# A change to a kernel

A Trainium2 kernel in Tile for eight cores. Each change is traced through the code before it is run; then its result is given, and at the end why.

## The inputs

From the reference program:

~~~python
kernel_name = 'mk_seq_postln_d2_jaxref_r8_8f603c'
~~~

The reference program's inputs, by name, type and shape, before any split over the cores:

~~~text
L0_attn_hidden_states: bfloat16 [16, 256, 128]
L0_attn_q_a: bfloat16 [16, 128, 64]
L0_attn_q_b: bfloat16 [16, 64, 8]
L0_attn_k_a: bfloat16 [16, 128, 64]
L0_attn_k_b: bfloat16 [16, 64, 8]
L0_attn_v_w: bfloat16 [128, 128]
L0_attn_v_b: bfloat16 [128]
L0_attn_o_w: bfloat16 [128, 128]
L0_attn_o_b: bfloat16 [128]
L0_ffn_w1_w: bfloat16 [512, 128]
L0_ffn_w1_s: bfloat16 [512]
L0_ffn_w2_w: bfloat16 [512, 128]
L0_ffn_w2_s: bfloat16 [512]
L0_ffn_h1_w: bfloat16 [512, 512]
L0_ffn_h1_s: bfloat16 [512]
L0_ffn_h2_w: bfloat16 [512, 512]
L0_ffn_h2_s: bfloat16 [512]
L0_ffn_w3_w: bfloat16 [128, 512]
L0_ffn_w3_s: bfloat16 [128]
L1_attn_W_qkv: bfloat16 [128, 384]
L1_attn_b_qkv: bfloat16 [384]
L1_attn_W_out: bfloat16 [128, 128]
L1_attn_b_out: bfloat16 [128]
L1_ffn_gate_W: bfloat16 [8, 128]
L1_ffn_gate_b: bfloat16 [8]
L1_ffn_wi_W: bfloat16 [512, 128]
L1_ffn_wi_b: bfloat16 [512]
L1_ffn_wo_W: bfloat16 [128, 512]
L1_ffn_wo_b: bfloat16 [128]
L1_ffn_lora_A: bfloat16 [8, 4, 128]
L1_ffn_lora_B: bfloat16 [8, 512, 4]
~~~

## The kernel

This version passes the check below. Lines that stand in the diff are not repeated here, as marked.

~~~python
from contextlib import ExitStack
from concourse import bass, mybir
# ... lines 3 to 8 stand in the diff
H = 16
P = 128
def input_shard_spec():
    return {"L0_attn_hidden_states": (("core_a", "core_b", "hbm"), None, None)}
def kernel(tc, ins, outs):
# ... lines 14 to 79 stand in the diff
        mhalf = const.tile([P, 2], F32, name="mhalf")
# ... lines 81 to 184 stand in the diff
            vo = va[:, :, :, 0:8]
            vi = pv[:].rearrange("p b (h e) -> p b h e", h=H)
            for b in range(2):
                if l == 0:
                    nc.vector.tensor_copy(out=vo[:, b], in_=vi[:, b])
# ... lines 190 to 203 stand in the diff
                    nc.tensor.matmul(out=sc[:, b, 0:256], lhsT=km[rs, i, 0:128], rhs=q[rs, :], start=True, stop=True)
                    if l == 0:
                        nc.tensor.matmul(out=sc[:, b, 256:384], lhsT=km[rs, i, 128:256], rhs=q[rs, 128:256],
                                         start=True, stop=True)
# ... lines 208 to 219 stand in the diff
                        nc.tensor.matmul(out=po[:, 0, h, :], lhsT=pr[:, b, 0:128], rhs=va[:, 0, h, :],
                                         start=True, stop=True)
                        nc.tensor.matmul(out=po[:, 1, h, :], lhsT=pr[:, b, 128:256], rhs=va[:, 0, h, :],
                                         start=True, stop=False)
                        nc.tensor.matmul(out=po[:, 1, h, :], lhsT=pr[:, b, 256:384], rhs=va[:, 1, h, :],
                                         start=False, stop=True)
                    else:
                        for qb in range(2):
                            for kb in range(2):
# ... lines 229 to 315 stand in the diff
            for b in range(2):
# ... lines 317 to 366 stand in the diff
~~~

## The check

Each version is built for the chip and then run in the instruction-level simulator with its race detector on. The run must end, and the outputs must be finite and agree with the reference within bounds. A version can fail by a data race, a semaphore race, a deadlock, NaN or inf, wrong values, a read of memory that it has not written, or a refusal by the build. The simulator fills memory that was never written with NaN and refuses most reads of bytes that still belong to an earlier tile. Tile gives a tile its slot at its first write; tiles of one tag take their slots in the order in which the code first writes them, while other ready work may be reordered; a deadlock over slots is found when the kernel is built.

## Change 1, to the kernel above

~~~diff
--- before.py
+++ after.py
@@ -3,6 +3,7 @@
 from concourse.masks import make_identity
 F32 = mybir.dt.float32
 BF = mybir.dt.bfloat16
+I32 = mybir.dt.int32
 ACT = mybir.ActivationFunctionType
 ALU = mybir.AluOpType
 AX = mybir.AxisListType
@@ -14,66 +15,83 @@
     nc = tc.nc
     out = outs[0]
     g = {k: v for k, v in ins.items()}
+    nosync = mybir.DependencyInfo(mybir.DependencyClass.NoSync, mybir.DependencyReason.DATA)
+    def after(a, b):
+        tc.add_manual_dep(a.ins, b.ins.name, nosync, reason="issue order")
     with ExitStack() as es:
         const = es.enter_context(tc.sbuf_pool(name="const", bufs=1))
-        ps = es.enter_context(tc.psum_pool(name="ps", bufs=2))
+        ps = es.enter_context(tc.psum_pool(name="ps", bufs=3))
         wk = es.enter_context(tc.sbuf_pool(name="wk", bufs=2))
+        mode = {"safe": False}
+        def ms_tile(shape, dt, name):
+            if mode["safe"]:
+                return ps.tile(shape, dt, name=name, tag="sc", bufs=2)
+            return ps.tile(shape, dt, name=name, tag="ms")
+        def po_tile():
+            if mode["safe"]:
+                return ps.tile([P, 2, H, 9], F32, name="po", tag="sc", bufs=2)
+            return ps.tile([P, 2, H, 9], F32, name="po", tag="po", bufs=1)
+        def wt(shape, dt, name, tag=None, bufs=2):
+            tag = tag or name
+            return wk.tile(shape, dt, name=name, tag=("f_" if mode["safe"] else "") + tag, bufs=bufs)
+        def sc_tile(shape, dt, name):
+            return ps.tile(shape, dt, name=name, tag="sc", bufs=2)
         x = g["L0_attn_hidden_states"]
         xf = x[:, :, :].rearrange("s t d -> (s t) d")
-        xT = const.tile([P, 512], BF, name="xT0")
-        nc.sync.dma_start_transpose(out=xT[:].rearrange("p (a t) -> p a t", a=1), in_=xf)
+        xt = const.tile([P, 4, P], BF, name="xtok")
+        nc.scalar.dma_start(out=xt[:], in_=xf.rearrange("(i p) d -> p i d", p=P))
+        def a_load(nm):
+            t = const.tile([P, 1, 1024], BF, name=nm + "aT")
+            v = g[f"L0_attn_{nm}_a"][:, :, :].rearrange("h (c par) r -> (h c) (par r)", par=2)
+            nc.sync.dma_start_transpose(out=t[:], in_=v)
+            return t
+        aT = {"k": a_load("k"), "q": a_load("q")}
+        bn = const.tile([32, 512], BF, name="bn")
+        nc.scalar.dma_start(out=bn[16:32, :], in_=g["L0_attn_k_b"][:, :, :].rearrange("h r e -> h (r e)"))
+        nc.scalar.dma_start(out=bn[0:16, :], in_=g["L0_attn_q_b"][:, :, :].rearrange("h r e -> h (r e)"))
+        vwn = const.tile([P, P], BF, name="vwn")
+        nc.scalar.dma_start(out=vwn[:], in_=g["L0_attn_v_w"][:, :])
         def load_T(name, rows, cols):
             nb = cols // 128
             t = const.tile([P, nb, rows], BF, name=name + "_T")
             nc.sync.dma_start_transpose(out=t[:], in_=g[name][:, :])
             return t
-        qa = {}
-        for nm in ("q", "k"):
-            t = const.tile([P, H, 64], BF, name=nm + "a_sb")
-            nc.scalar.dma_start(out=t[:], in_=g[f"L0_attn_{nm}_a"][:, :, :].rearrange("h d r -> d h r"))
-            qa[nm] = t
-        qbd = {}
-        for nm in ("q", "k"):
-            t = const.tile([P, 8, 16], BF, name=nm + "bd")
-            nc.vector.memset(t[:], 0.0)
-            src = g[f"L0_attn_{nm}_b"][:, :, :].rearrange("(p c) r e -> c r p e", c=2)
-            for c in range(2):
-                nc.gpsimd.dma_start(out=t[c * 64:(c + 1) * 64, :, c * 8:(c + 1) * 8], in_=src[c])
-            qbd[nm] = t
-        xt = const.tile([P, 4, P], BF, name="xtok")
-        nc.scalar.dma_start(out=xt[:], in_=xf.rearrange("(i p) d -> p i d", p=P))
-        vwT = load_T("L0_attn_v_w", 128, 128)
+        def bload(name, n):
+            t = const.tile([P, n], BF, name=name + "_b")
+            nc.sync.dma_start(out=t[:], in_=g[name][:].partition_broadcast(P))
+            return t
+        def sload(shape, src, name):
+            t = const.tile(shape, BF, name=name)
+            nc.sync.dma_start(out=t[:], in_=src)
+            return t
         owT = load_T("L0_attn_o_w", 128, 128)
+        vb0 = sload([P, 1], g["L0_attn_v_b"][:].rearrange("(p o) -> p o", o=1), "vb0")
+        ob0 = sload([1, P], g["L0_attn_o_b"][:].rearrange("(o n) -> o n", o=1), "ob0")
         w1T = load_T("L0_ffn_w1_w", 512, 128)
+        w1s = bload("L0_ffn_w1_s", 512)
         w2T = load_T("L0_ffn_w2_w", 512, 128)
+        w2s = bload("L0_ffn_w2_s", 512)
         h1T = load_T("L0_ffn_h1_w", 512, 512)
+        h1s = bload("L0_ffn_h1_s", 512)
         h2T = load_T("L0_ffn_h2_w", 512, 512)
+        h2s = bload("L0_ffn_h2_s", 512)
         w3T = load_T("L0_ffn_w3_w", 128, 512)
+        w3s = bload("L0_ffn_w3_s", 128)
+        wqkv = sload([P, 384], g["L1_attn_W_qkv"][:, :], "wqkv")
+        bq1 = sload([P, 3], g["L1_attn_b_qkv"][:].rearrange("(c p) -> p c", p=P), "bq1")
+        wout = sload([P, P], g["L1_attn_W_out"][:, :], "wout")
+        bo1 = sload([1, P], g["L1_attn_b_out"][:].rearrange("(o n) -> o n", o=1), "bo1")
         wiT = load_T("L1_ffn_wi_W", 512, 128)
         woT = load_T("L1_ffn_wo_W", 128, 512)
-        def bload(name, n):
-            t = const.tile([P, n], BF, name=name + "_b")
-            nc.gpsimd.dma_start(out=t[:], in_=g[name][:].partition_broadcast(P))
-            return t
-        w1s, w2s = bload("L0_ffn_w1_s", 512), bload("L0_ffn_w2_s", 512)
-        h1s, h2s = bload("L0_ffn_h1_s", 512), bload("L0_ffn_h2_s", 512)
-        w3s = bload("L0_ffn_w3_s", 128)
+        gw = sload([8, P], g["L1_ffn_gate_W"][:, :], "gw")
+        la = sload([32, P], g["L1_ffn_lora_A"][:, :, :].rearrange("e r d -> (e r) d"), "la")
+        lbn = sload([8, 512, 4], g["L1_ffn_lora_B"][:, :, :], "lbn")
         gbias = bload("L1_ffn_gate_b", 8)
-        wqkv = const.tile([P, 384], BF, name="wqkv")
-        nc.scalar.dma_start(out=wqkv[:], in_=g["L1_attn_W_qkv"][:, :])
-        wout = const.tile([P, P], BF, name="wout")
-        nc.scalar.dma_start(out=wout[:], in_=g["L1_attn_W_out"][:, :])
-        def col(src, name):
-            tb = const.tile([P, 1], BF, name=name + "_cb")
-            nc.gpsimd.dma_start(out=tb[:], in_=src.rearrange("(p o) -> p o", o=1))
-            return tb
-        vb0 = col(g["L0_attn_v_b"][:], "vb0")
-        bq1 = const.tile([P, 3], BF, name="bq1")
-        nc.gpsimd.dma_start(out=bq1[:], in_=g["L1_attn_b_qkv"][:].rearrange("(c p) -> p c", p=P))
-        bq1f = const.tile([P, 3], F32, name="bq1f")
-        nc.vector.tensor_copy(out=bq1f[:], in_=bq1[:])
         ident = const.tile([P, P], BF, name="ident")
         make_identity(nc, ident[:])
+        warm = const.tile([P, 1], F32, name="warm")
+        nc.vector.memset(warm[:], 0.0)
+        nc.scalar.activation(out=warm[:], in_=warm[:], func=ACT.Exp)
         mask4 = const.tile([P, 4], F32, name="mask4")
         nc.vector.tensor_reduce(out=mask4[:], in_=ident[:].rearrange("p (j i e) -> p i j e", j=4, i=4),
                                 axis=AX.XY, op=ALU.add)
@@ -81,104 +99,144 @@
         nc.vector.memset(mhalf[:], -0.5)
         ones = const.tile([P, P], BF, name="ones")
         nc.vector.memset(ones[:], 1.0)
-        wfold = {}
-        for nm in ("q", "k"):
-            aT = const.tile([P, 8, P], BF, name=nm + "aT")
-            pt = ps.tile([P, 8, P], BF, name="pt", tag="ms")
-            for p in range(8):
-                nc.tensor.transpose(out=pt[:, p, :], in_=qa[nm][:, 2 * p:2 * p + 2, :].rearrange("d h r -> d (h r)"),
-                                    identity=ident[:])
-            nc.vector.tensor_copy(out=aT[:], in_=pt[:])
-            pw = ps.tile([P, P], F32, name="pw", tag="ms")
-            for p in range(8):
-                nc.tensor.matmul(out=pw[:, p * 16:(p + 1) * 16], lhsT=aT[:, p, :], rhs=qbd[nm][:, p, :],
-                                 start=True, stop=True)
-            w = const.tile([P, P], BF, name=nm + "fold")
-            nc.scalar.copy(out=w[:], in_=pw[:])
-            wfold[nm] = w
-        def scale_w(wT, nb, n, s, mul=None):
-            for b in range(nb):
-                nc.gpsimd.tensor_tensor(out=wT[:, b, :], in0=wT[:, b, :], in1=s[:], op=ALU.mult)
-        nc.vector.tensor_scalar_mul(w2s[:], w2s[:], 0.5)
-        scale_w(w1T, 1, 512, w1s)
-        scale_w(w2T, 1, 512, w2s)
-        scale_w(h1T, 4, 512, h1s)
-        scale_w(h2T, 4, 512, h2s)
-        scale_w(w3T, 4, 128, w3s)
-        def const_row(name, bias_name, vcol=None, w=None, vscale=1.0):
-            t = const.tile([P, P], BF, name=name)
-            nc.gpsimd.memset(t[:], 0.0)
-            if vcol is None:
-                nc.gpsimd.dma_start(out=t[0:1, :], in_=g[bias_name][:].rearrange("(o n) -> o n", o=1))
-                return t
-            b = const.tile([1, P], BF, name=name + "_r")
-            nc.gpsimd.dma_start(out=b[:], in_=g[bias_name][:].rearrange("(o n) -> o n", o=1))
-            pr = ps.tile([1, P], F32, name="pr", tag="ms")
-            nc.tensor.matmul(out=pr[:], lhsT=vcol, rhs=w, start=True, stop=True)
-            nc.vector.scalar_tensor_tensor(out=t[0:1, :], in0=pr[:], scalar=vscale, in1=b[:],
-                                           op0=ALU.mult, op1=ALU.add)
-            return t
-        isE = float(1.0 / (128.0 ** 0.5))
-        c0 = const_row("c0", "L0_attn_o_b", vb0[:], owT[:, 0, :])
-        c1 = const_row("c1", "L1_attn_b_out", bq1[:, 2:3], wout[:], isE)
-        cwo = const_row("cwo", "L1_ffn_wo_b")
-        gw = const.tile([8, P], BF, name="gw")
-        nc.gpsimd.dma_start(out=gw[:], in_=g["L1_ffn_gate_W"][:, :])
-        la = const.tile([32, P], BF, name="la")
-        nc.gpsimd.dma_start(out=la[:], in_=g["L1_ffn_lora_A"][:, :, :].rearrange("e r d -> (e r) d"))
-        lbn = const.tile([8, 512, 4], BF, name="lbn")
-        nc.gpsimd.dma_start(out=lbn[:], in_=g["L1_ffn_lora_B"][:, :, :])
-        GA = const.tile([P, 40], BF, name="GA")
-        pg = ps.tile([P, 40], BF, name="pg", tag="ms")
-        nc.tensor.transpose(out=pg[:, 0:8], in_=gw[:], identity=ident[0:8, 0:8])
-        nc.tensor.transpose(out=pg[:, 8:40], in_=la[:], identity=ident[0:32, 0:32])
-        nc.vector.tensor_copy(out=GA[:, 0:8], in_=pg[:, 0:8])
-        nc.vector.tensor_copy(out=GA[:, 8:40].rearrange("p (r e) -> p r e", r=4),
-                              in_=pg[:, 8:40].rearrange("p (e r) -> p r e", r=4))
-        LB = const.tile([P, 512], BF, name="LB")
-        nc.gpsimd.memset(LB[:], 0.0)
-        nc.gpsimd.dma_start(out=LB[32:40, :], in_=g["L1_ffn_wi_b"][:].partition_broadcast(8))
-        pl = ps.tile([32, 512], F32, name="pl", tag="ff")
-        for r in range(4):
-            sel = const.tile([8, 32], BF, name=f"sel{r}")
-            nc.vector.memset(sel[:], 0.0)
-            nc.vector.tensor_copy(out=sel[:, r * 8:(r + 1) * 8], in_=ident[0:8, 0:8])
-            nc.tensor.matmul(out=pl[:], lhsT=sel[:], rhs=lbn[:, :, r], start=(r == 0), stop=(r == 3))
-        nc.vector.tensor_copy(out=LB[0:32, :], in_=pl[:])
-        ewt = const.tile([P, 8], F32, name="ewt")
-        for e in range(8):
-            nc.gpsimd.memset(ewt[:, e:e + 1], float(8 - e))
         vaug = {}
         for l in range(2):
             for s in range(2):
                 t = const.tile([P, 2, H, 9], BF, name=f"vaug{l}{s}")
                 nc.gpsimd.memset(t[:], 1.0)
                 vaug[l, s] = t
+        def dtransp(o, i):
+            v = i.rearrange("p (c par) -> p par c", par=2)
+            for par in range(2):
+                nc.tensor.transpose(out=o[64 * par:64 * par + 64, :], in_=v[:, par, :], identity=ident[:])
+        pb = ms_tile([P, 8, 32], BF, "pb")
+        for e in range(8):
+            src = bn[:].rearrange("h (r e) -> h e r", e=8)[:, e, :]
+            for par in range(2):
+                nc.tensor.transpose(out=pb[64 * par:64 * par + 64, e, :], in_=src, identity=ident[0:32, 0:32])
+        b2 = const.tile([P, 8, 32], BF, name="b2")
+        nc.vector.tensor_copy(out=b2[:], in_=pb[:])
+        xT = const.tile([P, 512], BF, name="xT0")
+        px = ms_tile([P, 4, P], BF, "px")
+        for i in range(4):
+            dtransp(px[:, i, :], xt[:, i, :])
+        nc.vector.tensor_copy(out=xT[:, 0:256], in_=px[:, 0:2, :].rearrange("p i t -> p (i t)"))
+        nc.scalar.copy(out=xT[:, 256:512], in_=px[:, 2:4, :].rearrange("p i t -> p (i t)"))
+        wfold = {}
+        for n, nm in enumerate(("k", "q")):
+            w = const.tile([P, P], BF, name=nm + "fold")
+            pw = sc_tile([P, 2, 512], F32, "pw")
+            off = 16 if nm == "k" else 0
+            for h in range(H):
+                for par in range(2):
+                    r = slice(64 * par, 64 * par + 64)
+                    nc.tensor.matmul(out=pw[r, par, h * 8:h * 8 + 8], lhsT=aT[nm][r, 0, h * 64:h * 64 + 64],
+                                     rhs=b2[r, :, off + h], start=True, stop=True)
+            for par in range(2):
+                r = slice(64 * par, 64 * par + 64)
+                if nm == "k":
+                    nc.vector.tensor_copy(out=w[r, :], in_=pw[r, par, 0:128])
+                else:
+                    nc.scalar.copy(out=w[r, :], in_=pw[r, par, 0:128])
+            wfold[nm] = w
+        vwT = const.tile([P, P], BF, name="vwT")
+        pvw = ms_tile([P, P], BF, "pvw")
+        dtransp(pvw[:], vwn[:])
+        nc.scalar.copy(out=vwT[:], in_=pvw[:])
+        bq1f = const.tile([P, 3], F32, name="bq1f")
+        isE = float(1.0 / (128.0 ** 0.5))
         am = {}
         for s in range(2):
-            t = const.tile([P, 2, P], BF, name=f"am{s}")
+            am[s] = const.tile([P, 2, P], BF, name=f"am{s}")
+        LB = const.tile([P, 512], BF, name="LB")
+        GA = const.tile([P, 40], BF, name="GA")
+        ewt = const.tile([P, 8], F32, name="ewt")
+        crow = {}
+        fin = {s: const.tile([P, 2, P], BF, name=f"fin{s}") for s in range(2)}
+        every = {s: const.tile([P, 8, 2 * P], BF, name=f"every{s}") for s in range(2)}
+        pin = {}
+        def const_row(name, b, vcol=None, w=None, vscale=1.0):
+            t = const.tile([P, P], BF, name=name)
             nc.gpsimd.memset(t[:], 0.0)
-            am[s] = t
-        fin = const.tile([P, 4, P], BF, name="fin")
-        def qkv(l, s, xTs):
-            q = wk.tile([P, 256], BF, name="qT", tag=f"qT{s}")
-            k = wk.tile([P, 256], BF, name="kT", tag=f"kT{s}")
-            km = wk.tile([P, 4, 256], BF, name="km", tag=f"km{s}")
+            if vcol is None:
+                nc.vector.tensor_copy(out=t[0:1, :], in_=b[:])
+            else:
+                pr = ms_tile([1, P], F32, "pr")
+                nc.tensor.matmul(out=pr[:], lhsT=vcol, rhs=w, start=True, stop=True)
+                nc.vector.scalar_tensor_tensor(out=t[0:1, :], in0=pr[:], scalar=vscale, in1=b[:],
+                                               op0=ALU.mult, op1=ALU.add)
+            crow[name] = t
+        def scale_w(eng, wT, nb, n, s):
+            eng.tensor_tensor(out=wT[:], in0=wT[:], in1=s[:].unsqueeze(1).to_broadcast([P, nb, n]), op=ALU.mult)
+        def prep_l0():
+            const_row("c0", ob0, vb0[:], owT[:, 0, :])
+            scale_w(nc.gpsimd, w1T, 1, 512, w1s)
+            nc.vector.tensor_scalar_mul(w2s[:], w2s[:], 0.5)
+            scale_w(nc.gpsimd, w2T, 1, 512, w2s)
+        def prep_l0b():
+            scale_w(nc.vector, h1T, 4, 512, h1s)
+            scale_w(nc.vector, h2T, 4, 512, h2s)
+            scale_w(nc.gpsimd, w3T, 4, 128, w3s)
+        def prep_l1():
+            nc.vector.tensor_copy(out=bq1f[:], in_=bq1[:])
+            const_row("c1", bo1, bq1[:, 2:3], wout[:], isE)
+            const_row("cwo", sload([1, P], g["L1_ffn_wo_b"][:].rearrange("(o n) -> o n", o=1), "bwo"))
+            pg = ms_tile([P, 40], BF, "pg")
+            nc.tensor.transpose(out=pg[:, 0:8], in_=gw[:], identity=ident[0:8, 0:8])
+            nc.tensor.transpose(out=pg[:, 8:40], in_=la[:], identity=ident[0:32, 0:32])
+            nc.vector.tensor_copy(out=GA[:, 0:8], in_=pg[:, 0:8])
+            nc.vector.tensor_copy(out=GA[:, 8:40].rearrange("p (r e) -> p r e", r=4),
+                                  in_=pg[:, 8:40].rearrange("p (e r) -> p r e", r=4))
+            nc.gpsimd.memset(LB[:], 0.0)
+            nc.sync.dma_start(out=LB[32:40, :], in_=g["L1_ffn_wi_b"][:].partition_broadcast(8))
+            pl = ms_tile([32, 512], F32, "plb")
+            for r in range(4):
+                sel = const.tile([8, 32], BF, name=f"sel{r}")
+                nc.gpsimd.memset(sel[:], 0.0)
+                nc.gpsimd.tensor_copy(out=sel[:, r * 8:(r + 1) * 8], in_=ident[0:8, 0:8])
+                nc.tensor.matmul(out=pl[:], lhsT=sel[:], rhs=lbn[:, :, r], start=(r == 0), stop=(r == 3))
+            nc.vector.tensor_copy(out=LB[0:32, :], in_=pl[:])
+            for e in range(8):
+                nc.gpsimd.memset(ewt[:, e:e + 1], float(8 - e))
+            for s in range(2):
+                nc.gpsimd.memset(am[s][:], 0.0)
+        def even_odd(xTs):
+            return xTs.rearrange("d (p b) -> d b p", b=2)
+        def qkv(l, s, xTs, fast=False):
+            q = wt([P, 256], BF, "qT", tag=f"qT{s}")
+            km = wt([P, 4, 256], BF, "km", tag=f"km{s}")
             wq = wfold["q"][:] if l == 0 else wqkv[:, 0:128]
             wkk = wfold["k"][:] if l == 0 else wqkv[:, 128:256]
-            wv = vwT[:, 0, :] if l == 0 else wqkv[:, 256:384]
-            pq = ps.tile([P, 2, 256], F32, name="pq", tag="ms")
-            nc.tensor.matmul(out=pq[:, 0, :], lhsT=wkk, rhs=xTs, start=True, stop=True)
-            nc.tensor.matmul(out=pq[:, 1, :], lhsT=wq, rhs=xTs, start=True, stop=True)
-            if l == 0:
-                nc.vector.tensor_copy(out=k[:], in_=pq[:, 0, :])
-                nc.vector.tensor_copy(out=q[:], in_=pq[:, 1, :])
+            wv = vwT[:] if l == 0 else wqkv[:, 256:384]
+            xq = xTs if l == 0 else even_odd(xTs)
+            if fast:
+                pk = ms_tile([P, 256], F32, "pk")
+                pq = ms_tile([P, 256], F32, "pq")
+                pk, pq = pk[:], pq[:]
             else:
-                nc.vector.tensor_scalar_add(k[:], pq[:, 0, :], bq1f[:, 1:2])
-                nc.vector.tensor_scalar_add(q[:], pq[:, 1, :], bq1f[:, 0:1])
-            for i in range(4):
-                nc.vector.tensor_scalar_mul(km[:, i, :], k[:], mask4[:, i:i + 1])
-            pv = ps.tile([P, 2, P], F32, name="pvv", tag="ms")
+                pkq = ms_tile([P, 2, 256], F32, "pkq")
+                pk, pq = pkq[:, 0, :], pkq[:, 1, :]
+            nc.tensor.matmul(out=pk, lhsT=wkk, rhs=xTs, start=True, stop=True)
+            if fast:
+                nc.vector.tensor_scalar_mul(km[:, 0, :], pk, mask4[:, 0:1])
+            nc.tensor.matmul(out=pq if l == 0 else pq.rearrange("p (b t) -> p b t", b=2), lhsT=wq, rhs=xq,
+                             start=True, stop=True)
+            if fast:
+                nc.scalar.copy(out=q[:], in_=pq)
+                nc.vector.tensor_scalar_mul(km[:, 1, :], pk, mask4[:, 1:2])
+                for i in (2, 3):
+                    nc.scalar.mul(km[:, i, :], pk, mask4[:, i:i + 1])
+            else:
+                k = wt([P, 256], BF, "kT", tag=f"kT{s}")
+                if l == 0:
+                    nc.vector.tensor_copy(out=k[:], in_=pk)
+                    nc.vector.tensor_copy(out=q[:], in_=pq)
+                else:
+                    nc.vector.tensor_scalar_add(k[:], pk, bq1f[:, 1:2])
+                    nc.vector.tensor_scalar_add(q[:], pq, bq1f[:, 0:1])
+                for i in range(4):
+                    nc.vector.tensor_scalar_mul(km[:, i, :], k[:], mask4[:, i:i + 1])
+            pv = ms_tile([P, 2, P], F32, "pvv")
             for b in range(2):
                 nc.tensor.matmul(out=pv[:, b, :], lhsT=xTs[:, b * P:(b + 1) * P], rhs=wv, start=True, stop=True)
             va = vaug[l, s]
@@ -190,14 +248,15 @@
                 else:
                     nc.vector.tensor_scalar_mul(vo[:, b], vi[:, b], isE)
             return q, km, va
-        def attn(l, s, q, km, va):
-            po = ps.tile([P, 2, H, 9], F32, name="po", tag="ms")
-            scale = float(1.0 / (8.0 ** 0.5)) if l == 0 else 1.0
+        SC = {0: float(1.0 / (8.0 ** 0.5)), 1: 1.0}
+        def attn(l, s, qkm, res):
+            q, km, va = qkm
+            po = po_tile()
             w = 384 if l == 0 else 512
             for c in range(8):
                 i, jj = c // 2, c % 2
-                sc = ps.tile([P, 2, 512], F32, name="sc", tag="sc")
-                pr = wk.tile([P, 2, 512], BF, name="pr", tag="prob", bufs=4)
+                sc = sc_tile([P, 2, 512], F32, "sc")
+                pr = wt([P, 2, 512], BF, "pr", tag="prob", bufs=6)
                 for b in range(2):
                     j = 2 * jj + b
                     rs = slice(32 * j, 32 * j + 32)
@@ -208,12 +267,14 @@
                     else:
                         nc.tensor.matmul(out=sc[:, b, 256:512], lhsT=km[rs, i, 128:256], rhs=q[rs, :],
                                          start=True, stop=True)
-                nc.scalar.activation(out=pr[:, :, 0:w], in_=sc[:, :, 0:w], func=ACT.Exp, scale=scale)
+                ex = nc.scalar.activation(out=pr[:, :, 0:w], in_=sc[:, :, 0:w], func=ACT.Exp, scale=SC[l])
+                if "exp_after" in pin:
+                    after(ex, pin.pop("exp_after"))
+                pin["last_exp"] = ex
                 if l == 0:
-                    for off in (0, 256):
-                        nc.gpsimd.affine_select(out=pr[:, :, off:off + 128], in_=pr[:, :, off:off + 128],
-                                                pattern=[[0, 2], [1, 128]], compare_op=ALU.is_ge, fill=0.0,
-                                                base=0, channel_multiplier=-1)
+                    dg = pr[:].rearrange("p b (u t) -> p b u t", u=4)[:, :, 0:3:2, :]
+                    nc.gpsimd.affine_select(out=dg, in_=dg, pattern=[[0, 2], [0, 2], [1, 128]],
+                                            compare_op=ALU.is_ge, fill=0.0, base=0, channel_multiplier=-1)
                 for b in range(2):
                     h = 4 * (2 * jj + b) + i
                     if l == 0:
@@ -229,87 +290,142 @@
                                 o = kb * 256 + qb * 128
                                 nc.tensor.matmul(out=po[:, qb, h, :], lhsT=pr[:, b, o:o + 128], rhs=va[:, kb, h, :],
                                                  start=(kb == 0), stop=(kb == 1))
-            rec = wk.tile([P, 2, H], F32, name="rec", tag=f"rec{l}{s}")
+                yield
+            res.append(normalize(l, s, po, True))
+        def normalize(l, s, po, checked):
+            rec = wt([P, 2, H], F32, "rec", tag="rec")
             nc.vector.reciprocal(out=rec[:], in_=po[:, :, :, 8])
-            y = wk.tile([P, 2, P], BF, name="y", tag="y")
+            y = wt([P, 2, P], BF, "y", tag="y")
             for qb in range(2):
                 nc.vector.tensor_tensor(out=y[:, qb, :].rearrange("p (h e) -> p h e", h=H), in0=po[:, qb, :, 0:8],
                                         in1=rec[:, qb, :].unsqueeze(2).to_broadcast([P, H, 8]), op=ALU.mult)
+            if checked:
+                ok = okt[s]
+                lo = wt([P, 2 * H], F32, "lo", tag="lo")
+                r = rec[:].rearrange("p b h -> p (b h)")
+                nc.vector.tensor_scalar(out=lo[:], in0=r, scalar1=1e25, scalar2=None, op0=ALU.is_le)
+                nc.vector.scalar_tensor_tensor(out=ok[:, l, :], in0=r, scalar=1e-27, in1=lo[:],
+                                               op0=ALU.is_ge, op1=ALU.mult)
             return y
+        okt = {s: const.tile([P, 2, 2 * H], BF, name=f"okt{s}") for s in range(2)}
+        def attn_safe(l, s, qkm):
+            q, km, va = qkm
+            po = po_tile()
+            for h in range(H):
+                i, j = h % 4, h // 4
+                rs = slice(32 * j, 32 * j + 32)
+                for qb in range(2):
+                    pss = ms_tile([P, 256], F32, "pss")
+                    nc.tensor.matmul(out=pss[:], lhsT=q[rs, qb * P:(qb + 1) * P], rhs=km[rs, i, :],
+                                     start=True, stop=True)
+                    sb = wt([P, 256], F32, "sb", tag="sb")
+                    nc.vector.tensor_copy(out=sb[:], in_=pss[:])
+                    if l == 0:
+                        nc.gpsimd.affine_select(out=sb[:], in_=sb[:], pattern=[[-1, 256]], compare_op=ALU.is_ge,
+                                                fill=-3.0e38, base=qb * P, channel_multiplier=1)
+                    mx = wt([P, 1], F32, "smx", tag="smx")
+                    nc.vector.tensor_reduce(out=mx[:], in_=sb[:], axis=AX.X, op=ALU.max)
+                    nc.vector.tensor_scalar_mul(mx[:], mx[:], -SC[l])
+                    pr = wt([P, 256], BF, "spr", tag="spr")
+                    nc.scalar.activation(out=pr[:], in_=sb[:], func=ACT.Exp, scale=SC[l], bias=mx[:])
+                    pt = ms_tile([P, 2, P], BF, "spt")
+                    for kb in range(2):
+                        nc.tensor.transpose(out=pt[:, kb, :], in_=pr[:, kb * P:(kb + 1) * P], identity=ident[:])
+                    pT = wt([P, 2, P], BF, "spT", tag="spT")
+                    nc.vector.tensor_copy(out=pT[:], in_=pt[:])
+                    for kb in range(2):
+                        nc.tensor.matmul(out=po[:, qb, h, :], lhsT=pT[:, kb, :], rhs=va[:, kb, h, :],
+                                         start=(kb == 0), stop=(kb == 1))
+            return normalize(l, s, po, False)
         def transp(y, tag):
-            pt = ps.tile([P, 2, P], BF, name="ptr", tag="ms")
+            pt = ms_tile([P, 2, P], BF, "ptr")
             for b in range(2):
                 nc.tensor.transpose(out=pt[:, b, :], in_=y[:, b, :], identity=ident[:])
-            o = wk.tile([P, 256], BF, name="oT", tag=tag)
+            o = wt([P, 256], BF, "oT", tag=tag)
             nc.vector.tensor_copy(out=o[:], in_=pt[:].rearrange("p b t -> p (b t)"))
             return o
-        def ln(pp, res, xn):
-            r = wk.tile([P, 2, P], F32, name="r", tag="r")
-            nc.vector.tensor_tensor(out=r[:], in0=pp, in1=res, op=ALU.add)
-            st = wk.tile([P, 2, 6], F32, name="st", tag="st")
-            mv = wk.tile([P, 2, 2], F32, name="mv", tag="mv")
-            for b in range(2):
-                nc.vector.bn_stats(out=st[:, b, :], in_=r[:, b, :])
+        def resid(pp, res_tok=None, res_T=None, cr=None):
+            if res_tok is not None:
+                nc.tensor.matmul(out=pp[:], lhsT=ident[:], rhs=res_tok, start=True, stop=False)
+            else:
+                for b in range(2):
+                    nc.tensor.matmul(out=pp[:, b, :], lhsT=res_T[:, b, :], rhs=ident[:], start=(b == 0), stop=False)
+            if cr is not None:
+                nc.tensor.matmul(out=pp[:], lhsT=ones[:], rhs=cr[:].unsqueeze(1).to_broadcast([P, 2, P]),
+                                 start=False, stop=False)
+        def ln(pp, xn):
+            st = wt([P, 2, 6], F32, "st", tag="st")
+            mv = wt([P, 2, 2], F32, "mv", tag="mv")
+            for b in range(2):
+                nc.vector.bn_stats(out=st[:, b, :], in_=pp[:, b, :])
                 nc.vector.bn_aggr(out=mv[:, b, :], in_=st[:, b, :])
-            ve = wk.tile([P, 2], F32, name="ve", tag="ve")
+            ve = wt([P, 2], F32, "ve", tag="ve")
             nc.vector.tensor_scalar_add(ve[:], mv[:, :, 1], 1e-5)
-            rs = wk.tile([P, 2], F32, name="rs", tag="rs")
-            nc.gpsimd.tensor_tensor(out=rs[:], in0=ve[:], in1=mhalf[:], op=ALU.pow)
-            for b in range(2):
-                nc.vector.tensor_scalar(out=xn[:, b, :], in0=r[:, b, :], scalar1=mv[:, b, 0:1], scalar2=rs[:, b:b + 1],
-                                        op0=ALU.subtract, op1=ALU.mult)
-        def proj_ln(y, w, crow, res, xn):
+            rs = wt([P, 2], F32, "rs", tag="rs")
+            i = nc.gpsimd.tensor_tensor(out=rs[:], in0=ve[:], in1=mhalf[:], op=ALU.pow)
+            for b in range(2):
+                nc.vector.tensor_scalar(out=xn[:, b, :], in0=pp[:, b, :], scalar1=mv[:, b, 0:1],
+                                        scalar2=rs[:, b:b + 1], op0=ALU.subtract, op1=ALU.mult)
+            return i
+        def proj_ln(y, w, cr, xn, res_tok=None, res_T=None):
+            pp = ms_tile([P, 2, P], F32, "pp")
+            resid(pp, res_tok, res_T, cr)
             yT = transp(y, "yT")
-            pp = ps.tile([P, 2, P], F32, name="pp", tag="ms")
-            for b in range(2):
-                nc.tensor.matmul(out=pp[:, b, :], lhsT=yT[:, b * P:(b + 1) * P], rhs=w, start=True, stop=False)
-                nc.tensor.matmul(out=pp[:, b, :], lhsT=ones[:], rhs=crow[:], start=False, stop=True)
-            ln(pp[:], res, xn)
-        def ffn0(xTs, res, xn):
-            h = wk.tile([P, 4, 256], BF, name="h0", tag="h0")
+            for b in range(2):
+                nc.tensor.matmul(out=pp[:, b, :], lhsT=yT[:, b * P:(b + 1) * P], rhs=w, start=False, stop=(b == 1))
+            return ln(pp, xn)
+        def ffn0(xTs, res, xn, s, fast):
+            h = wt([P, 4, 256], BF, "h0", tag="h0")
             for hf in range(2):
-                u1 = ps.tile([P, 2, 256], F32, name="u1", tag="ff")
-                u2 = ps.tile([P, 2, 256], F32, name="u2", tag="ff")
+                u1 = ms_tile([P, 2, 256], F32, "u1")
+                u2 = ms_tile([P, 2, 256], F32, "u2")
                 for m in range(2):
                     mt = hf * 2 + m
                     nc.tensor.matmul(out=u1[:, m, :], lhsT=w1T[:, 0, mt * P:(mt + 1) * P], rhs=xTs, start=True, stop=True)
                 for m in range(2):
                     mt = hf * 2 + m
                     nc.tensor.matmul(out=u2[:, m, :], lhsT=w2T[:, 0, mt * P:(mt + 1) * P], rhs=xTs, start=True, stop=True)
-                th = wk.tile([P, 2, 256], F32, name="th", tag="th")
-                nc.scalar.activation(out=th[:], in_=u1[:], func=ACT.Tanh, scale=0.5)
-                v = wk.tile([P, 2, 256], F32, name="v", tag="v")
+                th = wt([P, 2, 256], F32, "th", tag="th")
+                t = nc.scalar.activation(out=th[:], in_=u1[:], func=ACT.Tanh, scale=0.5)
+                if fast and s == 0 and hf == 0:
+                    pin["tanh0"] = t
+                v = wt([P, 2, 256], F32, "v", tag="v")
                 nc.vector.scalar_tensor_tensor(out=v[:], in0=th[:], scalar=1.0, in1=u2[:], op0=ALU.add, op1=ALU.mult)
                 nc.vector.tensor_tensor(out=h[:, 2 * hf:2 * hf + 2, :], in0=v[:], in1=u1[:], op=ALU.mult)
             for wT, tg in ((h1T, "h1"), (h2T, "h2")):
                 hn = wk.tile([P, 4, 256], BF, name=tg, tag=tg)
                 for hf in range(2):
-                    u = ps.tile([P, 2, 256], F32, name="u", tag="ff")
+                    u = ms_tile([P, 2, 256], F32, "u")
                     for m in range(2):
                         mt = hf * 2 + m
                         for kt in range(4):
                             nc.tensor.matmul(out=u[:, m, :], lhsT=wT[:, kt, mt * P:(mt + 1) * P], rhs=h[:, kt, :],
                                              start=(kt == 0), stop=(kt == 3))
-                    nc.scalar.activation(out=hn[:, 2 * hf:2 * hf + 2, :], in_=u[:], func=ACT.Gelu)
+                    ge = nc.scalar.activation(out=hn[:, 2 * hf:2 * hf + 2, :], in_=u[:], func=ACT.Gelu)
+                    if fast:
+                        if "gelu_after" in pin:
+                            after(ge, pin.pop("gelu_after"))
+                        pin["last_gelu"] = ge
                 h = hn
-            pp = ps.tile([P, 2, P], F32, name="pp", tag="ms")
+            pp = ms_tile([P, 2, P], F32, "pp")
+            resid(pp, res)
             for b in range(2):
                 for kt in range(4):
                     nc.tensor.matmul(out=pp[:, b, :], lhsT=h[:, kt, b * P:(b + 1) * P], rhs=w3T[:, kt, :],
-                                     start=(kt == 0), stop=(kt == 3))
-            ln(pp[:], res, xn)
+                                     start=False, stop=(b == 1 and kt == 3))
+            return ln(pp, xn)
         def ffn1(s, xTs, res, xn):
-            pl = ps.tile([P, 2, 40], F32, name="plg", tag="ms")
+            pl = ms_tile([P, 2, 40], F32, "plg")
             for b in range(2):
                 nc.tensor.matmul(out=pl[:, b, :], lhsT=xTs[:, b * P:(b + 1) * P], rhs=GA[:], start=True, stop=True)
-            lg = wk.tile([P, 2, 8], F32, name="lg", tag="lg")
+            lg = wt([P, 2, 8], F32, "lg", tag="lg")
             nc.vector.tensor_tensor(out=lg[:], in0=pl[:, :, 0:8], in1=gbias[:].unsqueeze(1).to_broadcast([P, 2, 8]), op=ALU.add)
-            mx = wk.tile([P, 2], F32, name="mx", tag="mx")
+            mx = wt([P, 2], F32, "mx", tag="mx")
             nc.vector.tensor_reduce(out=mx[:], in_=lg[:], axis=AX.X, op=ALU.max)
-            eq = wk.tile([P, 2, 8], F32, name="eq", tag="eq")
+            eq = wt([P, 2, 8], F32, "eq", tag="eq")
             nc.vector.tensor_tensor(out=eq[:], in0=lg[:], in1=mx[:].unsqueeze(2).to_broadcast([P, 2, 8]), op=ALU.is_ge)
             nc.vector.tensor_tensor(out=eq[:], in0=eq[:], in1=ewt[:].unsqueeze(1).to_broadcast([P, 2, 8]), op=ALU.mult)
-            m2 = wk.tile([P, 2], F32, name="m2", tag="m2")
+            m2 = wt([P, 2], F32, "m2", tag="m2")
             nc.vector.tensor_reduce(out=m2[:], in_=eq[:], axis=AX.X, op=ALU.max)
             a = am[s]
             nc.vector.tensor_tensor(out=a[:, :, 32:40], in0=eq[:], in1=m2[:].unsqueeze(2).to_broadcast([P, 2, 8]), op=ALU.is_equal)
@@ -317,50 +433,98 @@
                 nc.vector.tensor_tensor(out=a[:, b, 0:32].rearrange("p (r e) -> p r e", r=4),
                                         in0=pl[:, b, 8:40].rearrange("p (r e) -> p r e", r=4),
                                         in1=a[:, b, 32:40].unsqueeze(1).to_broadcast([P, 4, 8]), op=ALU.mult)
-            aT = transp(a, "aT")
-            h = wk.tile([P, 4, 256], BF, name="hr", tag="hr")
+            aT_ = transp(a, "aT")
+            h = wt([P, 4, 256], BF, "hr", tag="hr")
             for hf in range(2):
-                u = ps.tile([P, 2, 256], F32, name="u", tag="ff")
+                u = ms_tile([P, 2, 256], F32, "u")
                 for m in range(2):
                     ms_ = slice((hf * 2 + m) * P, (hf * 2 + m + 1) * P)
                     nc.tensor.matmul(out=u[:, m, :], lhsT=wiT[:, 0, ms_], rhs=xTs, start=True, stop=False)
-                    nc.tensor.matmul(out=u[:, m, :], lhsT=LB[:, ms_], rhs=aT[:], start=False, stop=True)
-                nc.scalar.activation(out=h[:, 2 * hf:2 * hf + 2, :], in_=u[:], func=ACT.Relu)
-            pp = ps.tile([P, 2, P], F32, name="pp", tag="ms")
+                    nc.tensor.matmul(out=u[:, m, :], lhsT=LB[:, ms_], rhs=aT_[:], start=False, stop=True)
+                if hf == 0 or s == 0:
+                    nc.vector.tensor_scalar_max(h[:, 2 * hf:2 * hf + 2, :], u[:], 0.0)
+                else:
+                    nc.scalar.activation(out=h[:, 2 * hf:2 * hf + 2, :], in_=u[:], func=ACT.Relu)
+            pp = ms_tile([P, 2, P], F32, "pp")
+            resid(pp, res, None, crow["cwo"])
             for b in range(2):
                 for kt in range(4):
                     nc.tensor.matmul(out=pp[:, b, :], lhsT=h[:, kt, b * P:(b + 1) * P], rhs=woT[:, kt, :],
-                                     start=(kt == 0), stop=False)
-                nc.tensor.matmul(out=pp[:, b, :], lhsT=ones[:], rhs=cwo[:], start=False, stop=True)
-            ln(pp[:], res, xn)
-        st = {}
-        for s in range(2):
-            q, km, va = qkv(0, s, xT[:, s * 256:(s + 1) * 256])
-            y = attn(0, s, q, km, va)
-            x1 = const.tile([P, 2, P], BF, name=f"x1_{s}")
-            proj_ln(y, owT[:, 0, :], c0, xt[:, 2 * s:2 * s + 2, :], x1)
-            st[s] = x1
-        for s in range(2):
-            x1 = st[s]
+                                     start=False, stop=(b == 1 and kt == 3))
+            return ln(pp, xn)
+        def xs(s):
+            return xT[:, s * 256:(s + 1) * 256]
+        def run(gen, at=None):
+            for n, _ in enumerate(gen):
+                if at and n in at:
+                    at[n]()
+        def post0(s, y, fast=True):
+            x1 = wt([P, 2, P], BF, "x1", tag=f"x1{s}")
+            p = proj_ln(y, owT[:, 0, :], crow["c0"], x1, res_tok=xt[:, 2 * s:2 * s + 2, :])
             x1T = transp(x1, f"xTa{s}")
-            x2 = const.tile([P, 2, P], BF, name=f"x2_{s}")
-            ffn0(x1T[:], x1[:], x2)
-            st[s] = x2
-        for s in range(2):
-            x2 = st[s]
-            x2T = transp(x2, f"xTb{s}")
-            q, km, va = qkv(1, s, x2T[:])
-            y = attn(1, s, q, km, va)
-            x3 = const.tile([P, 2, P], BF, name=f"x3_{s}")
-            proj_ln(y, wout[:], c1, x2[:], x3)
+            x2 = wt([P, 2, P], BF, "x2", tag=f"x2{s}")
+            ffn0(x1T[:], x1[:], x2, s, fast)
+            return transp(x2, f"xTb{s}"), p
+        def post1(s, y, x2T):
+            x3 = wt([P, 2, P], BF, "x3", tag=f"x3{s}")
+            proj_ln(y, wout[:], crow["c1"], x3, res_T=even_odd(x2T[:]))
             x3T = transp(x3, f"xTc{s}")
-            ffn1(s, x3T[:], x3[:], fin[:, 2 * s:2 * s + 2, :])
-        every = const.tile([P, 8, 4 * P], BF, name="every")
-        with tc.collective(replica_groups=[list(range(8))], shared_outs=[every[:]], sems=1) as cc:
-            inc = cc.remote_dma_broadcast_einops(every[:], fin[:].rearrange("p i d -> p (i d)"), remote_sem=cc.sems[0],
-                                                 repeat="R p f -> S p R f")
-            cc.wait_inc(cc.sems[0], inc, acquire=[every[:]])
-        of = out[:, :, :].rearrange("s t d -> (s t) d").rearrange("(r i p) d -> r p i d", r=8, i=4)
-        for r in range(8):
-            eng = nc.sync if r % 2 == 0 else nc.scalar
-            eng.dma_start(out=of[r], in_=every[:, r, :].rearrange("p (i d) -> p i d", i=4))
+            return ffn1(s, x3T[:], x3[:], fin[s])
+        def guard(s):
+            pk = ms_tile([1, 2 * 2 * H], F32, "pok")
+            nc.tensor.matmul(out=pk[:], lhsT=ones[:, 0:1], rhs=okt[s][:].rearrange("p l r -> p (l r)"),
+                             start=True, stop=True)
+            cf = wt([1, 1], F32, "cf", tag="cf")
+            nc.vector.tensor_reduce(out=cf[:], in_=pk[:], axis=AX.X, op=ALU.add)
+            ci = wt([1, 1], I32, "ci", tag="ci")
+            nc.vector.tensor_copy(out=ci[:], in_=cf[:])
+            good = nc.values_load(ci[0:1, 0:1], engines=[mybir.EngineType.PE, mybir.EngineType.Activation,
+                                                         mybir.EngineType.DVE, mybir.EngineType.Pool],
+                                  min_val=0, max_val=P * 4 * H)
+            mode["safe"] = True
+            with tc.If(good < P * 4 * H):
+                q0 = qkv(0, s, xs(s))
+                y = attn_safe(0, s, q0)
+                x2T, _ = post0(s, y, False)
+                q1 = qkv(1, s, x2T[:])
+                y = attn_safe(1, s, q1)
+                post1(s, y, x2T)
+            mode["safe"] = False
+        of = out[:, :, :].rearrange("(r s) (p b) d -> s p r (b d)", s=2, b=2)
+        def send(s, first):
+            with tc.collective(replica_groups=[list(range(8))], shared_outs=[every[s][:]], sems=1) as cc:
+                after(cc_sig(cc), first)
+                inc = cc.remote_dma_broadcast_einops(every[s][:], fin[s][:].rearrange("p b d -> p (b d)"),
+                                                     remote_sem=cc.sems[0], repeat="R p f -> S p R f")
+                cc.wait_inc(cc.sems[0], inc, acquire=[every[s][:]])
+            for k in range(2):
+                eng = nc.sync if k == 0 else nc.scalar
+                eng.dma_start(out=of[s][:, 4 * k:4 * k + 4], in_=every[s][:, 4 * k:4 * k + 4, :])
+        class cc_sig:
+            def __init__(self, cc):
+                self.ins = cc.barrier_signals[0]
+        q00 = qkv(0, 0, xs(0), fast=True)
+        ys = {}
+        box = {}
+        def q01():
+            box["q"] = qkv(0, 1, xs(1))
+        r = []
+        run(attn(0, 0, q00, r), {1: q01, 4: prep_l0})
+        run(attn(0, 1, box["q"], r), {2: prep_l0b})
+        pin["gelu_after"] = pin["last_exp"]
+        x2T0, p0 = post0(0, r[0])
+        after(pin["last_gelu"], pin["tanh0"])
+        x2T1, p1 = post0(1, r[1])
+        prep_l1()
+        pin["exp_after"] = pin["last_gelu"]
+        r = []
+        q10 = qkv(1, 0, x2T0[:])
+        run(attn(1, 0, q10, r))
+        q11 = qkv(1, 1, x2T1[:])
+        run(attn(1, 1, q11, r))
+        z0 = post1(0, r[0], x2T0)
+        guard(0)
+        send(0, p1)
+        z1 = post1(1, r[1], x2T1)
+        guard(1)
+        send(1, z0)
~~~

### Trace

1. The hunks, in order.
- `I32` is added.
- `ps` goes to `bufs=3`, with tags "ms" (3), "sc" (2) and "po" (1). The helpers `ms_tile`, `po_tile` and `wt` choose tags by `mode["safe"]`; `sc_tile` always takes "sc".
- Loads are reordered; `aT`, `bn` and `vwn` are new.
- `xT`, `vwT` and `wfold` are built by TensorE with permuted rows.
- Constant preparation moves into `prep_l0`, `prep_l0b` and `prep_l1`.
- `qkv` gains a fast form and an even/odd query order for layer 1.
- `attn` becomes a generator. `normalize` fills `okt`. `attn_safe` and `guard` are new.
- `resid` puts the residual into PSUM, and `ln` reads PSUM.
- `fin` and `every` are split by s, with two collectives.
- Manual edges come through `after`.

2. PSUM space. The largest "ms" tiles are [P,2,256] F32 and `plb` [32,512] F32, 2048 bytes each, so three banks. "sc" is [P,2,512] F32, two banks twice, so four. `po` is 2*16*9*4 = 1152 bytes, one bank. 3+4+1 = 8. The Trainium skill's PSUM page gives eight 2 KiB banks, so it fits exactly. Safe mode adds no tag, since it uses "sc" with `bufs=2`.

3. Do the folded weights come out right? `aT[nm]` is the transpose of "(h c) (par r)", 1024 by 128, so `aT[64*par+r, h*64+c]` is a[h, 2c+par, r]. `bn` rows 0..15 are q and 16..31 are k. `pb[64*par+r, e, row]` is bn[row, r*8+e]. For h=0, k: `off + h` = 16, lhsT is [64,64], rhs is [64,8], and the output is partitions 64*par.., columns 0..7. For h=15: columns 120..127, b2 column 31. So w[64*par+c, h*8+e] holds input dimension 2c+par. `dtransp` places the same dimension at 64*par+c for `xT` and `vwT`, so all three contractions agree.

4. Can the two row tiles of `pw` collide? par 0 reads SBUF rows 0..63 and writes `pw[r, 0, ...]`; par 1 reads 64..127 and writes `pw[r, 1, ...]`. The second index steps 512 F32, one bank. Row tiles therefore write different banks. In `pb` both halves read rows 0..31, the same row tile, at different column tiles. Transposed runs are 8, 32 or 128 bf16, even and aligned, so every pair fills a word.

5. First reads under the new names. `ident` is made before its first use in `pb`. `crow["c0"]` is set in `prep_l0` at trip n=4 of the first attention, before `post0(0)`. `box["q"]` is set at n=1, before the second `attn`. `h1T`, `h2T` and `w3T` are scaled at n=2 of the second. `bq1f`, `LB`, `GA`, `ewt`, `am`, `c1` and `cwo` come from `prep_l1`, traced before `qkv(1, 0, ...)`. `am[s]` is zeroed whole, then 0..39 is written, so the transpose reads no unwritten column. `LB` is zeroed, then rows 32..39 and 0..31 are filled.

6. The fast `qkv`: `pk`, `pq` and `pvv` take three "ms" slots. `km[:, 0..1]` comes from VectorE and `km[:, 2..3]` from ScalarE, both reading `pk`'s bank. An overlap would be a PSUM collision, but Tile serialises two engines on one bank within a tensor. `k` is not created on that path and is not read there.

7. The mask: `dg` views u = 0 and u = 2, columns 0..127 and 256..383, which are k0×q0 and k1×q1. The pattern `[[0, 2], [0, 2], [1, 128]]` with multiplier -1 keeps q >= k in each. Columns 128..255 are k0×q1 and need no mask.

8. Token order in layer 1. `even_odd` puts token 2p+b at (b, p) for the query. Keys and values stay natural, and layer 1 has no mask, so only output rows permute. The residual uses `even_odd(x2T[:])` as lhsT against `ident`, giving row p of block b = token 2p+b. `of` uses "(p b)" and "(r s)" with s=2, so `every[s][:, r, b*128+d]` lands at sequence 2r+s, token 2p+b. This agrees.

9. Accumulation in `pp`. With `res_tok`, one start=True matmul covers all 256 columns. With `res_T`, b=0 starts and b=1 has start=False. The skill's PSUM page states that the first clears bits over the whole bank and quadrants, so b=1 overwrites and later matmuls add. No other start=True enters that bank before `ln`. `crow` is nonzero in row 0 only, and `ones` as lhsT adds that row once. On the chip the missing stop on b=0 changes nothing, as `last_mm` has no observable effect there.

10. VectorE operands: bn_stats and tensor_scalar read only `pp` from PSUM. `v` takes `th` (SBUF) with `u2`; the next takes `v` with `u1`. One PSUM tensor input each. GpSimd receives `ve`, `mhalf`, `dg`, `sb`, weights and other tiles such as `ident`, `ci` and `fin[s]`, all SBUF.

11. Slots: could "ms" deadlock? `pp` is first written by `resid`, then `ptr` by `transp`. Two of three slots are held, and earlier tiles drain without later ones. `y` has two slots: layer 0's `r[0]` and `r[1]` fill both, and layer 1 reuses them after `post0` transposes. `po`, one slot, is freed by `normalize`, which exhausting the generator always reaches. In safe mode the first writes are pss, spt, po. pss is freed by the copy to `sb`, so po gets a slot and the other rotates. `pp` with `ptr`, `u1` with `u2`, and `plg` with `ptr` need two each, and two exist.

12. The manual edges. `gelu_after` makes the first Gelu follow the last layer-0 Exp, which was traced earlier. `after(pin["last_gelu"], pin["tanh0"])` repeats a data order. `exp_after` makes layer 1's first Exp follow s=1's last Gelu, needed anyway only by a later trace. All point backwards, so no cycle appears.

13. The guard count: `okt[s]` is [P,2,32], and both layers are written before `guard(s)`. Each good entry is 1, the matmul sums 128 rows, and the reduce sums 64: 8192. `P * 4 * H` = 8192, so `good < 8192` is false for normal denominators. The sum is exact in F32. The If body issues on PE, ScalarE, VectorE and Pool only; no DMA stands in it, matching the four loaded engines. If it ran, it would rewrite `fin[s]` before `send(s)` reads it.

14. The collectives: `send(0, p1)` and `send(1, z0)` each own `every[s]` and one semaphore. `p1` and `z0` are the GpSimd instructions returned by `ln`, carrying `.ins`. The ready signals follow earlier work only. How the builder allocates the two semaphores and exposes `barrier_signals` is not printed; the Trainium skill does not say. Reads of `every[s]` follow `wait_inc(..., acquire=...)`.

15. Weighing: no fault was found. The riskiest new access is the conditional rewrite of `fin[s]` beside the split collective; the 8192 count closes the branch, and `acquire=[every[s][:]]` closes the final read. The unseen builder behaviour around `tc.If` and `barrier_signals` is the remaining doubt. The forecast is a pass.

Verdict before the run: it passes the check (chance of passing: 77 in 100).

### Result

The version passed the check.

## Why change 1 passed

A near version deadlocked:

~~~text
concourse.bass_interp.DeadlockException: Deadlock detected!
Tile y_1901 (needed by I-1272, BassTileConditionalBlock from kernel.py::474) is waiting for a slot of tag 'y' (without tag= or offset=, a tile's tag is its name) of pool 'wk' (bufs=2); only 1 of that tag's slots is held (by y_1162), but this control-flow block can't start until as many are free as its body uses.
If the tiles on a line above must be live at the same time, raise bufs= for their tag or give some of them another tag.
Core 0, ins I-2648, InstRemoteDMABroadcastHostgenTriggerAnt from kernel.py::485 deadlocked waiting for instruction I-2644, InstTensorScalarPtr from kernel.py::357 to complete in instruction I-2648
[cut]
~~~

From that version to this one (the hunks that bear on the fault; 13 others are left out):

~~~diff
--- before.py
+++ after.py
@@ -23,6 +23,16 @@
         ps = es.enter_context(tc.psum_pool(name="ps", bufs=3))
         wk = es.enter_context(tc.sbuf_pool(name="wk", bufs=2))
+        mode = {"safe": False}
         def ms_tile(shape, dt, name):
+            if mode["safe"]:
+                return ps.tile(shape, dt, name=name, tag="sc", bufs=2)
             return ps.tile(shape, dt, name=name, tag="ms")
+        def po_tile():
+            if mode["safe"]:
+                return ps.tile([P, 2, H, 9], F32, name="po", tag="sc", bufs=2)
+            return ps.tile([P, 2, H, 9], F32, name="po", tag="po", bufs=1)
+        def wt(shape, dt, name, tag=None, bufs=2):
+            tag = tag or name
+            return wk.tile(shape, dt, name=name, tag=("f_" if mode["safe"] else "") + tag, bufs=bufs)
         def sc_tile(shape, dt, name):
             return ps.tile(shape, dt, name=name, tag="sc", bufs=2)
@@ -284,7 +294,7 @@
             res.append(normalize(l, s, po, True))
         def normalize(l, s, po, checked):
-            rec = wk.tile([P, 2, H], F32, name="rec", tag="rec")
+            rec = wt([P, 2, H], F32, "rec", tag="rec")
             nc.vector.reciprocal(out=rec[:], in_=po[:, :, :, 8])
-            y = wk.tile([P, 2, P], BF, name="y", tag="y")
+            y = wt([P, 2, P], BF, "y", tag="y")
             for qb in range(2):
                 nc.vector.tensor_tensor(out=y[:, qb, :].rearrange("p (h e) -> p h e", h=H), in0=po[:, qb, :, 0:8],
@@ -465,11 +475,12 @@
             nc.tensor.matmul(out=pk[:], lhsT=ones[:, 0:1], rhs=okt[s][:].rearrange("p l r -> p (l r)"),
                              start=True, stop=True)
-            cf = wk.tile([1, 1], F32, name="cf", tag="cf")
+            cf = wt([1, 1], F32, "cf", tag="cf")
             nc.vector.tensor_reduce(out=cf[:], in_=pk[:], axis=AX.X, op=ALU.add)
-            ci = wk.tile([1, 1], I32, name="ci", tag="ci")
+            ci = wt([1, 1], I32, "ci", tag="ci")
             nc.vector.tensor_copy(out=ci[:], in_=cf[:])
             good = nc.values_load(ci[0:1, 0:1], engines=[mybir.EngineType.PE, mybir.EngineType.Activation,
                                                          mybir.EngineType.DVE, mybir.EngineType.Pool],
                                   min_val=0, max_val=P * 4 * H)
+            mode["safe"] = True
             with tc.If(good < P * 4 * H):
                 q0 = qkv(0, s, xs(s))
@@ -479,4 +490,5 @@
                 y = attn_safe(1, s, q1)
                 post1(s, y, x2T)
+            mode["safe"] = False
         of = out[:, :, :].rearrange("(r s) (p b) d -> s p r (b d)", s=2, b=2)
         def send(s, first):
~~~

The easiest place to break is slot allocation around `with tc.If(good < P * 4 * H):`. The message on the near version states the deciding rule: the control-flow block cannot start until as many slots of a tag are free as its body uses.

The body calls `attn_safe` twice, and each call makes a `y` through `normalize`. In the near version those used tag `y`, `bufs=2`, and `y_1162` still held one slot. That tile is likely `r[1]` of layer 1. Its reader, the transpose in `post1(1, r[1], x2T1)`, is traced after `guard(0)`, so the block waited on a tile whose release came later. Why that transpose could not overtake the block is not printed. Likely its `ms` tiles come after the block's `ms` tiles in first-write order. The blocked trigger I-2648 is downstream.

Here `mode["safe"] = True` before the block makes `wt` prefix the tag, so the body's `y` is `f_y`, with two slots that no tile outside the guarded bodies uses. Its PSUM tiles move to `sc`, whose earlier tiles outside the guarded bodies all come from folding and from attention traced before `guard(0)`, so later `ms` work owes them nothing. Only `hn` keeps shared tags `h1` and `h2`, whose earlier users outside the guarded bodies were traced in layer 0. `mode["safe"] = False` restores the ordinary tags.

On a chip. No chip run of this version is shown, and a pass in the simulator leaves that open.

The trace in hindsight. The outcome was right, but the real risk was not closed. Step 11 decided slots: "layer 0's `r[0]` and `r[1]` fill both, and layer 1 reuses them after `post0` transposes" is true, yet it stops before `guard(0)`, where layer 1's `r[1]` still holds a `y` slot. It weighs the body's own `sc` slots, but never how many slots of each tag must be free before the block can start, nor the `f_` prefix. Its count for `plg` with `ptr` is too high, though harmless: nothing that frees `plg` waits for `ptr`, so one slot would do for that pair.

Step 15 ranks the risk wrongly, though its doubt about `tc.If` names the right block: "The riskiest new access is the conditional rewrite of `fin[s]`". The near version shows the block's slots were riskier, closed by `wt` and `ms_tile`. The 8192 count does not close that: the near version waited before the block started.

Step 14 rested on unseen builder behaviour; the pass shows the simulator accepted both collectives. Whether the guarded body gives right values stays not run, if the denominators were normal as step 13 assumes.

To carry over. When a conditional block is put between a tile's write and its last read, count per tag the slots its body uses against tiles still live whose readers are traced after the block, and check that the body has tags of its own where they clash.
